# A change to a kernel

A Trainium2 kernel in Tile. Each change is traced through the code before it is run; then its result is given, and at the end why.

## The inputs

From the reference program:

~~~python
kernel_name = 'mk_decoder_preln_d1_seqx_r4_6cbac6'
~~~

The reference program's inputs, by name, type and shape:

~~~text
x: float32 [4, 512, 256]
ctx_1024: float32 [4, 1601, 256]
mask_BxSxS2_bk1: bool [4, 512, 1601]
L0_attn_W_in: float32 [1024, 256]
L0_attn_W_conv: float32 [512, 1, 4]
L0_attn_b_conv: float32 [512]
L0_attn_W_x: float32 [32, 512]
L0_attn_W_dt: float32 [512, 512]
L0_attn_b_dt: float32 [512]
L0_attn_W_out: float32 [256, 512]
L0_attn_A_log: float32 [512, 16]
L0_attn_D: float32 [512]
L0_xattn_Wq: float32 [256, 256]
L0_xattn_bq: float32 [256]
L0_xattn_Wk: float32 [256, 256]
L0_xattn_bk: float32 [256]
L0_xattn_Wv: float32 [256, 256]
L0_xattn_bv: float32 [256]
L0_xattn_Wo: float32 [256, 256]
L0_xattn_bo: float32 [256]
L0_ffn_Wg: float32 [8, 256]
L0_ffn_W1: float32 [8, 704, 256]
L0_ffn_W2: float32 [8, 704, 256]
L0_ffn_W3: float32 [8, 256, 704]
~~~

## The kernel

This version passes the check below.

~~~python
from contextlib import ExitStack
import concourse.bass as bass
import concourse.tile as tile
from concourse import mybir
from concourse.bass import IndirectOffsetOnAxis
F32 = mybir.dt.float32
FPR = mybir.dt.float32r
BF = mybir.dt.bfloat16
U8 = mybir.dt.uint8
I32 = mybir.dt.int32
U32 = mybir.dt.uint32
AF = mybir.ActivationFunctionType
ALU = mybir.AluOpType
AX = mybir.AxisListType
PSUM = bass.MemoryType.PSUM
DRAM = bass.MemoryType.DRAM
MULT, ADD, SUB, MAX, MIN = ALU.mult, ALU.add, ALU.subtract, ALU.max, ALU.min
NB, S, D, DI, NS = 4, 512, 256, 512, 16
CK, WIN = 1601, 512
NE, H = 8, 704
T = NB * S
CAP, NTL = 640, 5
XGR = 2048
ROW = D + 2
EPS = 1e-5
NEG = -1.0e9
C_BCONV, C_WCONV, C_ALOG, C_D, C_BDT, C_BQ, C_BK, C_BV, C_END = 0, 4, 20, 84, 88, 92, 94, 96, 98
def body(tc, x, ctx, mask, small, bo, winT, wdtT, wxB, woutT, wqT, wkT, wv, woT, wgT, w12, w3, out):
    nc = tc.nc
    V, G, A, P, SP = nc.vector, nc.gpsimd, nc.scalar, nc.tensor, nc.sync
    main = ExitStack()
    dp = main.enter_context(tc.tile_pool(name="dram", bufs=1, space=DRAM))
    x2d = dp.tile([T, D], F32, name="x2d")
    xg = dp.tile([NE * XGR, ROW], F32, name="xg")
    bd = dp.tile([NB, NS, S], F32, name="bd")
    const = main.enter_context(tc.tile_pool(name="const", bufs=1))
    def ct(shape, dt, name):
        return const.tile(shape, dt, tag=name, name=name)
    phF, phS = ExitStack(), ExitStack()
    sb = phF.enter_context(tc.tile_pool(name="sb", bufs=1, side="right"))
    ss = phS.enter_context(tc.tile_pool(name="ss", bufs=1, side="left"))
    psm = phF.enter_context(tc.tile_pool(name="psm", bufs=3, space=PSUM))
    pst = phF.enter_context(tc.tile_pool(name="pst", bufs=2, space=PSUM))
    psb = phS.enter_context(tc.tile_pool(name="psb", bufs=3, space=PSUM))
    def wt(shape, name, pool=ss):
        return pool.tile(shape, F32, tag=name, name=name)
    A.preload_act_table_set("natural_log_exp_and_others")
    xt, xf = {}, {}
    def load_x(b, to, name):
        to[b] = sb.tile([128, 4, D], F32, tag="xt", bufs=3, name=f"{name}{b}")
        SP.dma_start(to[b], x[b * S:(b + 1) * S, :].rearrange("(c p) d -> p c d", p=128))
    load_x(0, xt, "xa")
    sm = ct([128, C_END], F32, "sm")
    SP.dma_start(sm, small)
    w_in0 = ss.tile([128, 4, 2, 128], F32, tag="a", bufs=4, name="w_in0")
    SP.dma_start(w_in0, winT[0:4].rearrange("j p c m -> p j c m"))
    w_xB = wt([128, 4, 16], "w_xB")
    SP.dma_start(w_xB, wxB)
    w_dt0 = ss.tile([128, 4, 4, 128], F32, tag="a", bufs=4, name="w_dt0")
    SP.dma_start(w_dt0, wdtT.rearrange("j p c m -> p j c m"))
    w_out = wt([128, 4, D], "w_out", sb)
    w_q = ct([128, 2, D], F32, "w_q")
    w_k = ct([128, 2, D], F32, "w_k")
    w_g = ct([128, 2, NE], F32, "w_g")
    ident = ct([128, 128], F32, "ident")
    G.memset(ident, 1.0)
    G.affine_select(ident, ident, [[-1, 128]], ALU.is_equal, 0.0, base=0, channel_multiplier=1)
    half = ct([128, 4], F32, "half")
    G.memset(half, -0.5)
    negA = ct([128, 4, NS], F32, "negA")
    A.activation(negA.rearrange("p a b -> p (a b)"), sm[:, C_ALOG:C_ALOG + 64], AF.Exp)
    V.tensor_scalar(negA.rearrange("p a b -> p (a b)"), negA.rearrange("p a b -> p (a b)"), -1.0, None, MULT)
    flags = ct([128, 24], F32, "flags")
    G.memset(flags, 0.0)
    ones_bf = ct([128, 128], BF, "ones_bf")
    G.memset(ones_bf, 1.0)
    tri_bf = ct([128, 128], BF, "tri_bf")
    G.affine_select(tri_bf, ones_bf, [[1, 128]], ALU.is_gt, 0.0, base=0, channel_multiplier=-1)
    negi_bf = ct([128, 128], BF, "negi_bf")
    G.memset(negi_bf, NEG)
    G.affine_select(negi_bf, negi_bf, [[-1, 128]], ALU.is_equal, 0.0, base=0, channel_multiplier=1)
    iota8 = ct([128, 8], F32, "iota8")
    G.iota(iota8, [[1, 8]], base=0, channel_multiplier=0, allow_small_or_imprecise_dtypes=True)
    base8 = ct([128, 8], F32, "base8")
    G.iota(base8, [[XGR, 8]], base=0, channel_multiplier=0, allow_small_or_imprecise_dtypes=True)
    tokid = ct([128, 16], I32, "tokid")
    G.iota(tokid, [[128, 16]], base=0, channel_multiplier=1)
    kc1 = ct([128, 13], F32, "kc1")
    G.iota(kc1, [[-128, 13]], base=2048, channel_multiplier=-1, allow_small_or_imprecise_dtypes=True)
    kc2 = ct([128, 13], F32, "kc2")
    G.iota(kc2, [[128, 13]], base=1, channel_multiplier=1, allow_small_or_imprecise_dtypes=True)
    macc = ct([128, NE], BF, "macc")
    G.memset(macc, 0.0)
    wvo = ct([128, 2, D], F32, "wvo")
    bob = ct([128, D], F32, "bob")
    def cp(eng, o, i):
        if eng == "a":
            A.activation(o, i, AF.Identity)
        elif eng == "v":
            V.tensor_copy(o, i)
        else:
            G.tensor_copy(o, i)
    def mm_ps(name):
        return psm.tile([128, 512], F32, tag="mm", name=name)
    def tp_ps(name):
        return pst.tile([128, 512], F32, tag="tp", name=name)
    def prefill():
        fill = ss.tile([128, NTL, ROW], F32, tag="u", bufs=2, name="fill")
        G.memset(fill, 0.0)
        for j in range(NTL):
            G.iota(fill[:, j, D + 1:D + 2].bitcast(I32), [[0, 1]], base=T + j * 128, channel_multiplier=1)
        for e in range(NE):
            SP.dma_start(xg[e * XGR:e * XGR + CAP, :].rearrange("(j p) d -> p j d", p=128), fill)
        SP.dma_start(out[T:T + CAP, :].rearrange("(j p) d -> p j d", p=128), fill[:, :, 0:D])
    def prep_w():
        wvt = sb.tile([128, 2, D], F32, tag="fx", bufs=5, name="wvt")
        SP.dma_start(wvt, wv)
        wot = sb.tile([128, 2, D], F32, tag="fx", bufs=5, name="wot")
        SP.dma_start(wot, woT)
        bor = sb.tile([1, D], F32, tag="bor", name="bor")
        SP.dma_start(bor, bo)
        onesr = sb.tile([1, 128], F32, tag="onesr", name="onesr")
        G.memset(onesr, 1.0)
        ps = mm_ps("ps_wvo")
        for j in range(2):
            for c in range(2):
                P.matmul(ps[:, j * D:(j + 1) * D], wvt[:, c, j * 128:(j + 1) * 128], wot[:, c, :],
                         start=c == 0, stop=c == 1)
        cp("v", wvo.rearrange("p a b -> p (a b)"), ps)
        bvb = sb.tile([128, 2, 128], F32, tag="p", bufs=2, name="bvb")
        for c in range(2):
            V.tensor_copy(bvb[:, c, :], sm[:, C_BV + c:C_BV + c + 1].to_broadcast([128, 128]))
        ps = mm_ps("ps_bo")
        for c in range(2):
            P.matmul(ps[:, 0:D], bvb[:, c, :], wot[:, c, :], start=c == 0, stop=False)
        P.matmul(ps[:, 0:D], onesr, bor, start=False, stop=True)
        cp("v", bob, ps[:, 0:D])
    def rstd_of(var, n):
        t = sb.tile([128, n], F32, tag=f"rs{n}", bufs=3, name="rs")
        V.tensor_scalar(t, var, EPS, None, ADD)
        r = sb.tile([128, n], F32, tag=f"rr{n}", bufs=3, name="rr")
        G.tensor_tensor(r, t, half[:, 0:n], ALU.pow)
        return r
    def stats(mv, src):
        st = sb.tile([128, 6], F32, tag="st", bufs=3, name="st")
        V.bn_stats(st, src)
        V.bn_aggr(mv, st)
    st8 = {}
    ZHOLD = True
    def a_steps(b, part="A"):
        d = st8.setdefault(b, {})
        xn = {}
        def s_ln():
            mv = sb.tile([128, 4, 2], F32, tag="mv2", bufs=2, name=f"mv1{b}")
            for tt in range(4):
                stats(mv[:, tt, :], xt[b][:, tt, :])
            r = rstd_of(mv[:, :, 1], 4)
            for tt in range(4):
                xn[tt] = sb.tile([128, D], F32, tag="xn", bufs=4, name=f"xn{b}_{tt}")
                V.tensor_scalar(xn[tt], xt[b][:, tt, :], mv[:, tt, 0:1], r[:, tt:tt + 1], SUB, MULT)
        def s_tp():
            d["xnT"] = sb.tile([128, 2, S], F32, tag="fx", bufs=5, name=f"xnT{b}")
            for c in range(2):
                ps = tp_ps(f"ps_xnT{b}{c}")
                for tt in range(4):
                    P.transpose(ps[:, tt * 128:(tt + 1) * 128], xn[tt][:, c * 128:(c + 1) * 128], ident)
                cp("a" if c else "v", d["xnT"][:, c, :], ps)
        def s_in(j):
            def f():
                if j == 0:
                    d["xs"] = ss.tile([128, 4, S], F32, tag="xs", bufs=1, name=f"xs{b}")
                if j == 4:
                    d["sr"] = ss.tile([128, 4, S], F32, tag="sr", bufs=1, name=f"sr{b}")
                if b == 0 and j < 4:
                    w_in = w_in0[:, j]
                else:
                    w_in = ss.tile([128, 2, 128], F32, tag="w_in", bufs=3, name=f"w_in{b}{j}")
                    SP.dma_start(w_in, winT[j])
                ps = mm_ps(f"ps_in{b}{j}")
                for c in range(2):
                    P.matmul(ps, w_in[:, c, :], d["xnT"][:, c, :], start=c == 0, stop=c == 1)
                if j >= 4:
                    cp("a", d["sr"][:, j - 4, :], ps)
                else:
                    o = d["xs"][:, j, :]
                    w = C_WCONV + 4 * j
                    A.activation(o, ps, AF.Identity, bias=sm[:, C_BCONV + j:C_BCONV + j + 1], scale=sm[:, w + 3:w + 4])
                    for s in range(1, 4):
                        V.scalar_tensor_tensor(o[:, s:], ps[:, 0:S - s], sm[:, w + 3 - s:w + 4 - s], o[:, s:], MULT, ADD)
            return f
        def s_silu():
            for t in ([d["xs"]] if b < NB else []) + ([st8[b - 1]["sr"]] if b else []):
                f = t.rearrange("p a b -> p (a b)")
                A.activation(f, f, AF.Silu)
            tc.keep_in_program_order(A.preload_act_table_set("natural_log_exp_and_others"))
        def s_B():
            ps = mm_ps(f"ps_B{b}")
            for k in range(4):
                P.matmul(ps[0:NS, :], w_xB[:, k, :], d["xs"][:, k, :], start=k == 0, stop=k == 3)
            bT = ss.tile([NS, S], F32, tag="bT", bufs=1, name=f"bT{b}")
            cp("v", bT, ps[0:NS, :])
            SP.dma_start(bd[b], bT)
            d["B"] = ss.tile([128, 4, NS], F32, tag="B", bufs=2, name=f"B{b}")
            ps = tp_ps(f"ps_Bt{b}")
            for tt in range(4):
                P.transpose(ps[:, tt * NS:(tt + 1) * NS], bT[:, tt * 128:(tt + 1) * 128], ident[0:NS, 0:NS])
            cp("v", d["B"].rearrange("p a b -> p (a b)"), ps[:, 0:64])
        def s_dt(h):
            def f():
                if h == 0:
                    d["dt"] = ss.tile([128, 4, S], F32, tag="dt", bufs=2, name=f"dt{b}")
                    d["u"] = ss.tile([128, 4, S], F32, tag="u", bufs=2, name=f"u{b}")
                for i in range(2):
                    j = 2 * h + i
                    if b == 0:
                        w_dt = w_dt0[:, j]
                    else:
                        w_dt = ss.tile([128, 4, 128], F32, tag="w_dt", bufs=2, name=f"w_dt{b}{j}")
                        SP.dma_start(w_dt, wdtT[j])
                    ps = mm_ps(f"ps_dt{b}{j}")
                    for k in range(4):
                        P.matmul(ps, w_dt[:, k, :], d["xs"][:, k, :], start=k == 0, stop=k == 3)
                    bj = sm[:, C_BDT + j:C_BDT + j + 1]
                    V.tensor_scalar(d["dt"][:, j, :], ps, bj, 40.0, ADD, MIN)
                    if ZHOLD:
                        d[f"psz{j}"] = ps
                    else:
                        A.activation(d["u"][:, j, :], ps, AF.Identity, bias=bj)
            return f
        def s_sp(h):
            def f():
                z = d["u"][:, 2 * h:2 * h + 2, :].rearrange("p a b -> p (a b)")
                t = d["dt"][:, 2 * h:2 * h + 2, :].rearrange("p a b -> p (a b)")
                xs = d["xs"][:, 2 * h:2 * h + 2, :].rearrange("p a b -> p (a b)")
                A.activation(t, t, AF.Exp)
                A.activation(t, t, AF.Ln, bias=1.0)
                if ZHOLD:
                    for j in (2 * h, 2 * h + 1):
                        o = d["dt"][:, j, :]
                        V.scalar_tensor_tensor(o, d[f"psz{j}"], sm[:, C_BDT + j:C_BDT + j + 1], o, ADD, MAX)
                else:
                    V.tensor_tensor(t, t, z, MAX)
                V.tensor_tensor(z, t, xs, MULT)
            return f
        def s_uT(h):
            def f():
                if h == 0:
                    d["uT"] = ss.tile([128, 4, DI], F32, tag="uT", bufs=1, name=f"uT{b}")
                for q in range(2):
                    ps = tp_ps(f"ps_uT{b}{h}{q}")
                    for i in range(2):
                        for j in range(2):
                            tt = 2 * q + i
                            P.transpose(ps[:, (2 * i + j) * 128:(2 * i + j + 1) * 128], d["u"][:, 2 * h + j, tt * 128:(tt + 1) * 128], ident)
                    cp("a" if q else "v", d["uT"][:, 2 * q:2 * q + 2, h * 256:(h + 1) * 256], ps.rearrange("p (a b) -> p a b", a=2))
            return f
        if part == "R":
            return [s_in(j) for j in range(4, 8)]
        if b == NB:
            return [s_silu]
        return [s_ln, s_tp] + [s_in(j) for j in range(4)] + [s_silu, s_B] + [
            s_dt(0), s_sp(0), s_dt(1), s_sp(1), s_uT(0), s_uT(1)]
    PATHS = ["BABBABBABBBBBBBB"] * 3 + ["BABABABABABABABA"]
    BENG = "a"
    cnt = [0]
    S1N = 5
    ACC = "dddddddddddddddd"
    def s_n(b, n):
        d = st8[b]
        if n == S1N:
            a = d["S1"] = ss.tile([128, 4, S], F32, tag="S1", bufs=1, name=f"S1{b}")
        else:
            a = ss.tile([128, 4, S], F32, tag="a", bufs=4, name=f"a{b}_{n}")
        if PATHS[b][n] == "A":
            for j in range(4):
                A.activation(a[:, j, :], d["dt"][:, j, :], AF.Exp, scale=negA[:, j, n:n + 1])
            bt = []
            for tt in range(4):
                t = ss.tile([128, DI], F32, tag="bt", bufs=4, name=f"bt{b}_{n}_{tt}")
                eng = BENG[cnt[0] % len(BENG)]
                cnt[0] += 1
                sc = d["B"][:, tt, n:n + 1]
                if eng == "a":
                    A.activation(t, d["uT"][:, tt, :], AF.Copy, scale=sc)
                elif eng == "g":
                    G.tensor_scalar(t, d["uT"][:, tt, :], sc, 1.0, MULT, MULT)
                else:
                    V.tensor_scalar(t, d["uT"][:, tt, :], sc, None, MULT)
                bt.append(t)
            for j in range(4):
                ps = psb.tile([128, 512], F32, tag="b", name=f"ps_b{b}_{n}_{j}")
                for tt in range(4):
                    P.transpose(ps[:, tt * 128:(tt + 1) * 128], bt[tt][:, j * 128:(j + 1) * 128], ident)
                V.tensor_tensor_scan(a[:, j, :], a[:, j, :], ps, 0.0, MULT, ADD)
        else:
            bb = ss.tile([128, S], F32, tag="bb", bufs=2, name=f"bb{b}_{n}")
            SP.dma_start(bb, bd[b, n:n + 1, :].partition_broadcast(128))
            G.tensor_tensor(a, d["u"], bb.unsqueeze(1).to_broadcast([128, 4, S]), MULT)
            for j in range(4):
                ps = psb.tile([128, 512], F32, tag="b", name=f"ps_b{b}_{n}_{j}")
                A.activation(ps, d["dt"][:, j, :], AF.Exp, scale=negA[:, j, n:n + 1])
                V.tensor_tensor_scan(a[:, j, :], ps, a[:, j, :], 0.0, MULT, ADD)
        if n == 0:
            d["S"] = ss.tile([128, 4, S], F32, tag="S", bufs=2, name=f"S{b}")
            for j in range(4):
                V.scalar_tensor_tensor(d["S"][:, j, :], d["xs"][:, j, :], sm[:, C_D + j:C_D + j + 1], a[:, j, :], MULT, ADD)
        else:
            def flat(t):
                return t.rearrange("p a b -> p (a b)")
            def acc(eng, o, i):
                if eng == "d":
                    G.dma_start(o, i, accum_op=ADD)
                else:
                    {"g": G, "v": V}[eng].tensor_tensor(o, o, i, ADD)
            if n != S1N:
                acc(ACC[n], flat(d["S1" if n % 2 and n > S1N else "S"]), flat(a))
            if n == NS - 1 and b < NB - 1:
                acc("d", flat(d["S"]), flat(d["S1"]))
    k0 = []
    def windows():
        cs = sb.tile([128, NB, 13], F32, tag="cs", name="cs")
        for b in range(NB):
            mk = ss.tile([128, 4, CK + 3], U8, tag="a", bufs=4, name=f"mk{b}")
            G.memset(mk[:, :, CK:], 1)
            SP.dma_start(mk[:, :, 0:CK], mask[b * S:(b + 1) * S, :].rearrange("(c p) k -> p c k", p=128))
            mi = mk.bitcast(I32)
            for i, j in ((0, 1), (2, 3), (0, 2)):
                V.tensor_tensor(mi[:, i, :], mi[:, i, :], mi[:, j, :], ALU.bitwise_and)
            mb = ss.tile([128, 13 * 128], BF, tag="a", bufs=4, name=f"mb{b}")
            G.memset(mb[:, CK:], 1.0)
            A.activation(mb[:, 0:CK], mk[:, 0, 0:CK], AF.Copy)
            ps = tp_ps(f"ps_cnt{b}")
            for kc in range(13):
                P.matmul(ps[:, kc:kc + 1], mb[:, kc * 128:(kc + 1) * 128], ones_bf[:, 0:1], start=True, stop=True)
            V.tensor_copy(cs[:, b, :], ps[:, 0:13])
        t = sb.tile([128, 2, NB, 13], F32, tag="kt", name="kt")
        for i, kc in enumerate((kc1, kc2)):
            V.scalar_tensor_tensor(t[:, i, :, :], cs, 127.5, kc.unsqueeze(1).to_broadcast([128, NB, 13]), ALU.is_lt, MULT)
        m = sb.tile([128, 2 * NB], F32, tag="km", name="km")
        V.tensor_reduce(m, t.rearrange("p a b c -> p (a b) c"), AX.X, MAX)
        r = sb.tile([1, 4, NB], F32, tag="kr", name="kr")
        for h in range(2):
            ps = tp_ps(f"ps_k{h}")
            for i in range(NB):
                P.transpose(ps[0:1, i * 128:(i + 1) * 128], m[:, h * NB + i:h * NB + i + 1], ident)
            V.tensor_reduce(r[:, h, :], ps[0:1, :].rearrange("p (a b) -> p a b", a=NB), AX.X, MAX)
        V.tensor_scalar(r[:, 2, :], r[:, 0, :], -1.0, 2048.0, MULT, ADD)
        V.tensor_scalar(r[:, 2, :], r[:, 2, :], float(CK - WIN), None, MIN)
        V.tensor_tensor(r[:, 3, :], r[:, 1, :], r[:, 2, :], SUB)
        V.tensor_scalar(flags[0:1, 0:NB], r[:, 3, :], WIN + 0.5, None, ALU.is_gt)
        ki = sb.tile([1, NB], I32, tag="ki", name="ki")
        V.tensor_copy(ki, r[:, 2, :])
        for b in range(NB):
            k0.append(nc.values_load(ki[0:1, b:b + 1], min_val=0, max_val=CK - WIN,
                                     engines=[mybir.EngineType.SP, mybir.EngineType.Pool]))
    def k_steps(b):
        L = []
        d = st8.setdefault(b, {})
        def s_win():
            d["cx"] = sb.tile([128, 4, D], F32, tag="fx", bufs=5, name=f"cx{b}")
            SP.dma_start(d["cx"], ctx[b, bass.ds(k0[b], WIN), :].rearrange("(c p) d -> p c d", p=128))
            d["mw"] = sb.tile([128, 4, WIN], BF, tag="mw", name=f"mw{b}")
            G.dma_start(d["mw"], mask[b * S:(b + 1) * S, bass.ds(k0[b], WIN)].rearrange("(c p) k -> p c k", p=128))
        def s_cT():
            d["cxT"] = sb.tile([128, 2, WIN], F32, tag="fx", bufs=5, name=f"cxT{b}")
            for c in range(2):
                ps = tp_ps(f"ps_cxT{b}{c}")
                for kc in range(4):
                    P.transpose(ps[:, kc * 128:(kc + 1) * 128], d["cx"][:, kc, c * 128:(c + 1) * 128], ident)
                cp("a" if c else "v", d["cxT"][:, c, :], ps)
        def s_K(j):
            def f():
                if j == 0:
                    d["KT"] = sb.tile([128, 2, WIN], F32, tag="KT", name=f"KT{b}")
                ps = mm_ps(f"ps_K{b}{j}")
                for c in range(2):
                    P.matmul(ps, w_k[:, c, j * 128:(j + 1) * 128], d["cxT"][:, c, :], start=c == 0, stop=c == 1)
                A.activation(d["KT"][:, j, :], ps, AF.Identity, bias=sm[:, C_BK + j:C_BK + j + 1])
            return f
        def s_V(h):
            def f():
                if h == 0:
                    d["VT"] = sb.tile([128, 4, D], F32, tag="VT", name=f"VT{b}")
                ps = mm_ps(f"ps_V{b}{h}")
                for i in range(2):
                    kc = 2 * h + i
                    for c in range(2):
                        P.matmul(ps[:, i * D:(i + 1) * D], d["cxT"][:, c, kc * 128:(kc + 1) * 128], wvo[:, c, :],
                                 start=c == 0, stop=c == 1)
                V.tensor_tensor(d["VT"][:, 2 * h:2 * h + 2, :], ps.rearrange("p (a b) -> p a b", a=2),
                                bob.unsqueeze(1).to_broadcast([128, 2, D]), ADD)
            return f
        L += [s_win, s_cT] + [s_K(0), s_K(1), s_V(0), s_V(1)]
        return L
    def f_steps(b):
        L = []
        d = st8[b]
        def s_y(j):
            def f():
                if b == NB - 1:
                    V.tensor_tensor(d["S"][:, j, :], d["S"][:, j, :], d["S1"][:, j, :], ADD)
                V.tensor_tensor(d["S"][:, j, :], d["S"][:, j, :], d["sr"][:, j, :], MULT)
            return f
        def s_out(tt):
            def f():
                if tt == 0:
                    d["mv2"] = sb.tile([128, 4, 2], F32, tag="mv2", bufs=2, name=f"mv2{b}")
                ps = mm_ps(f"ps_out{b}{tt}")
                for j in range(4):
                    P.matmul(ps[:, 0:D], d["S"][:, j, tt * 128:(tt + 1) * 128], w_out[:, j, :], start=j == 0, stop=j == 3)
                x2 = xf[b][:, tt, :]
                V.tensor_tensor(x2, ps[:, 0:D], x2, ADD)
                r0 = b * S + tt * 128
                SP.dma_start(x2d[r0:r0 + 128, :], x2)
                stats(d["mv2"][:, tt, :], x2)
            return f
        def s_ln2():
            r = rstd_of(d["mv2"][:, :, 1], 4)
            for tt in range(4):
                d[f"x2n{tt}"] = sb.tile([128, D], F32, tag="xn", bufs=4, name=f"x2n{b}{tt}")
                V.tensor_scalar(d[f"x2n{tt}"], xf[b][:, tt, :], d["mv2"][:, tt, 0:1], r[:, tt:tt + 1], SUB, MULT)
        def s_tp():
            d["x2T"] = sb.tile([128, 2, S], F32, tag="fx", bufs=5, name=f"x2T{b}")
            for c in range(2):
                ps = tp_ps(f"ps_x2T{b}{c}")
                for tt in range(4):
                    P.transpose(ps[:, tt * 128:(tt + 1) * 128], d[f"x2n{tt}"][:, c * 128:(c + 1) * 128], ident)
                cp("a" if c else "v", d["x2T"][:, c, :], ps)
        def s_Q(j):
            def f():
                if j == 0:
                    d["QT"] = sb.tile([128, 2, S], F32, tag="fx", bufs=5, name=f"QT{b}")
                ps = mm_ps(f"ps_Q{b}{j}")
                for c in range(2):
                    P.matmul(ps, w_q[:, c, j * 128:(j + 1) * 128], d["x2T"][:, c, :], start=c == 0, stop=c == 1)
                A.activation(d["QT"][:, j, :], ps, AF.Identity, bias=sm[:, C_BQ + j:C_BQ + j + 1])
            return f
        def s_sc(qt):
            def f():
                ps = mm_ps(f"ps_s{b}{qt}")
                for c in range(2):
                    P.matmul(ps, d["QT"][:, c, qt * 128:(qt + 1) * 128], d["KT"][:, c, :], start=c == 0, stop=False)
                P.matmul(ps, negi_bf, d["mw"][:, qt, :], start=False, stop=True)
                nm = d[f"nm{qt}"] = sb.tile([128, 3], F32, tag="nm", bufs=4, name=f"nm{b}{qt}")
                V.tensor_reduce(nm[:, 0:1], ps, AX.X, MAX, negate=True)
                V.tensor_scalar(flags[:, 4 + 4 * b + qt:5 + 4 * b + qt], nm[:, 0:1], 5e8, None, ALU.is_gt)
                p = d[f"p{qt}"] = sb.tile([128, WIN], F32, tag="p", bufs=2, name=f"p{b}{qt}")
                A.activation(p, ps, AF.Exp, bias=nm[:, 0:1], accum_out=nm[:, 1:2])
                V.reciprocal(nm[:, 2:3], nm[:, 1:2])
            return f
        def s_av(qt):
            def f():
                p, nm = d[f"p{qt}"], d[f"nm{qt}"]
                pp = tp_ps(f"ps_p{b}{qt}")
                for kc in range(4):
                    P.transpose(pp[:, kc * 128:(kc + 1) * 128], p[:, kc * 128:(kc + 1) * 128], ident)
                pT = sb.tile([128, WIN], F32, tag="pT", bufs=2, name=f"pT{b}{qt}")
                cp("a", pT, pp)
                po = mm_ps(f"ps_o{b}{qt}")
                for kc in range(4):
                    P.matmul(po[:, 0:D], pT[:, kc * 128:(kc + 1) * 128], d["VT"][:, kc, :], start=kc == 0, stop=kc == 3)
                x3 = sb.tile([128, D], F32, tag="x3", bufs=2, name=f"x3{b}{qt}")
                V.scalar_tensor_tensor(x3, po[:, 0:D], nm[:, 2:3], xf[b][:, qt, :], MULT, ADD)
                r0 = b * S + qt * 128
                SP.dma_start(out[r0:r0 + 128, :], x3)
                d[f"x3{qt}"] = x3
                if qt % 2 == 0:
                    d["mv3"] = sb.tile([128, 2, 2], F32, tag="mv3", bufs=2, name=f"mv3{b}{qt}")
                stats(d["mv3"][:, qt % 2, :], x3)
            return f
        def s_rows(g):
            def f():
                r = rstd_of(d["mv3"][:, :, 1], 2)
                rows = sb.tile([128, 2, 2, ROW], F32, tag="rows", bufs=2, name=f"rows{b}{g}")
                d["rows"] = rows
                pg = tp_ps(f"ps_g{b}{g}")
                for i in range(2):
                    qt = 2 * g + i
                    V.tensor_scalar(rows[:, i, :, 0:D], d[f"x3{qt}"].unsqueeze(1).to_broadcast([128, 2, D]),
                                    d["mv3"][:, i, 0:1], r[:, i:i + 1], SUB, MULT)
                    pt = tp_ps(f"ps_x3T{b}{qt}")
                    for c in range(2):
                        P.transpose(pt[:, c * 128:(c + 1) * 128], rows[:, i, 0, c * 128:(c + 1) * 128], ident)
                    xT = sb.tile([128, 2, 128], F32, tag="xT", bufs=2, name=f"xT{b}{qt}")
                    cp("a", xT.rearrange("p a b -> p (a b)"), pt[:, 0:256])
                    for c in range(2):
                        P.matmul(pg[:, i * NE:(i + 1) * NE], xT[:, c, :], w_g[:, c, :], start=c == 0, stop=c == 1)
                sc = sb.tile([128, 2, NE], F32, tag="sc", bufs=2, name=f"sc{b}{g}")
                V.tensor_copy(sc.rearrange("p a b -> p (a b)"), pg[:, 0:2 * NE])
                d["sc"] = sc
            return f
        def s_route(g):
            def f():
                sc, rows = d["sc"], d["rows"]
                mx = sb.tile([128, 2, 8], F32, tag="mx", bufs=2, name=f"mx{b}{g}")
                ix = sb.tile([128, 2, 8], U32, tag="ix", bufs=2, name=f"ix{b}{g}")
                for i in range(2):
                    V.max(mx[:, i, :], sc[:, i, :])
                    V.max_index(ix[:, i, :], mx[:, i, :], sc[:, i, :])
                ixf = sb.tile([128, 2, 2], F32, tag="ixf", bufs=2, name=f"ixf{b}{g}")
                V.tensor_copy(ixf, ix[:, :, 0:2])
                oh = sb.tile([128, 4, NE], F32, tag="oh", bufs=2, name=f"oh{b}{g}")
                V.tensor_tensor(oh, iota8.unsqueeze(1).to_broadcast([128, 4, NE]),
                                ixf.rearrange("p a b -> p (a b)").unsqueeze(2).to_broadcast([128, 4, NE]), ALU.is_equal)
                oh4 = oh.rearrange("p (a b) e -> p a b e", a=2)
                m = sb.tile([128, 2, NE], BF, tag="m", bufs=2, name=f"m{b}{g}")
                V.tensor_tensor(m, oh4[:, :, 0, :], oh4[:, :, 1, :], ADD)
                pr = tp_ps(f"ps_r{b}{g}")
                for i in range(2):
                    o = pr[:, i * NE:(i + 1) * NE]
                    P.matmul(o, tri_bf, m[:, i, :], start=True, stop=False)
                    P.matmul(o, ones_bf, macc, start=False, stop=i == 0)
                    if i:
                        P.matmul(o, ones_bf, m[:, 0, :], start=False, stop=True)
                for i in range(2):
                    V.tensor_tensor(macc, macc, m[:, i, :], ADD)
                rk = sb.tile([128, 2, NE], F32, tag="rk", bufs=2, name=f"rk{b}{g}")
                V.tensor_tensor(rk, pr[:, 0:2 * NE].rearrange("p (a e) -> p a e", a=2),
                                base8.unsqueeze(1).to_broadcast([128, 2, NE]), ADD)
                V.tensor_tensor(oh4, oh4, rk.unsqueeze(2).to_broadcast([128, 2, 2, NE]), MULT)
                sl = sb.tile([128, 4], F32, tag="sl", bufs=2, name=f"sl{b}{g}")
                V.tensor_reduce(sl, oh, AX.X, ADD)
                si = sb.tile([128, 4], U32, tag="si", bufs=2, name=f"si{b}{g}")
                V.tensor_copy(si, sl)
                t0 = 4 * b + 2 * g
                V.tensor_copy(rows[:, :, :, D], mx[:, :, 0:2])
                V.tensor_copy(rows[:, :, :, D + 1].bitcast(I32), tokid[:, t0:t0 + 2].unsqueeze(2).to_broadcast([128, 2, 2]))
                for i in range(2):
                    for k in range(2):
                        n = 2 * i + k
                        ins = G.indirect_dma_start(xg[:, :], IndirectOffsetOnAxis(ap=si[:, n:n + 1], axis=0), rows[:, i, k, :], None)
                        tc.declare_no_dep(ins.ins, group="xg", reason="the rows differ")
                        tc.add_to_no_dep_group("xg", ins.ins)
            return f
        L += [s_y(j) for j in range(4)] + [s_out(t) for t in range(4)] + [s_ln2, s_tp, s_Q(0), s_Q(1)]
        L += [s_sc(0), s_sc(1), s_av(0), s_sc(2), s_av(1), s_rows(0), s_sc(3), s_route(0), s_av(2), s_av(3), s_rows(1), s_route(1)]
        return L
    for f in a_steps(0):
        f()
    windows()
    load_x(1, xt, "xa")
    prep_w()
    for t, a in ((w_k, wkT), (w_q, wqT), (w_out, woutT), (w_g, wgT)):
        SP.dma_start(t, a)
    TURNS = {"R": (0.0, 3.0), "F": (4.0, 13.0), "A": (1.0, 9.0), "k": (9.0, 10.0), "K": (13.0, 15.0)}
    TURNS3 = {"R": (0.0, 3.0), "F": (0.0, 9.0), "A": (3.0, 4.0), "k": (6.0, 7.0), "K": (9.0, 12.0)}
    for b in range(NB):
        if b > 0:
            load_x(b - 1, xf, "xf")
        if b == 0:
            prefill()
        elif b + 1 < NB:
            load_x(b + 1, xt, "xa")
        tn = TURNS if b + 1 < NB else TURNS3
        lists = []
        if b > 0:
            F = f_steps(b - 1)
            for f in F[0:4]:
                f()
            lists.append((F[4:], *tn["F"]))
        lists.append((a_steps(b, "R"), *tn["R"]))
        lists.append((a_steps(b + 1), *tn["A"]))
        K = k_steps(b)
        lists += [(K[0:1], *tn["k"]), (K[1:], *tn["K"])]
        side = sorted(((t0 + (t1 - t0) * i / len(L), k, i, f) for k, (L, t0, t1) in enumerate(lists) for i, f in enumerate(L)),
                      key=lambda v: v[:3])
        for n in range(NS):
            s_n(b, n)
            while side and side[0][0] <= n:
                side.pop(0)[3]()
        for v in side:
            v[3]()
    load_x(NB - 1, xf, "xf")
    F = f_steps(NB - 1)
    for f in F[0:8]:
        f()
    phS.close()
    mo = ExitStack()
    mw = mo.enter_context(tc.tile_pool(name="mw", bufs=1, side="left"))
    for f in F[8:]:
        f()
    ps = tp_ps("ps_tot")
    P.matmul(ps[:, 0:NE], ones_bf, macc, start=True, stop=True)
    tot = sb.tile([128, NE], F32, tag="tot", name="tot")
    V.tensor_scalar(tot, ps[:, 0:NE], CAP + 0.5, None, ALU.is_gt)
    V.tensor_reduce(flags[:, 20:21], tot, AX.X, MAX)
    fm = sb.tile([128, 1], F32, tag="fm", name="fm")
    V.tensor_reduce(fm, flags, AX.X, MAX)
    ps = tp_ps("ps_fl")
    P.transpose(ps[0:1, 0:128], fm, ident)
    bad_f = ct([1, 1], F32, "bad_f")
    V.tensor_reduce(bad_f, ps[0:1, 0:128], AX.X, MAX)
    bad_i = ct([1, 1], I32, "bad_i")
    V.tensor_copy(bad_i, bad_f)
    HT = CAP // 2
    def split(hi, lo, src):
        A.activation(hi, src, AF.Copy)
        V.tensor_tensor(lo, src, hi.bitcast(F32), SUB)
    def load_w(e):
        wa = mw.tile([128, 2, 2 * H], F32, tag="wa", bufs=2, name=f"wa{e}")
        for c in range(2):
            SP.dma_start(wa[:, c, :], w12[e, :, c, :])
        wb = mw.tile([128, 6, D], F32, tag="wb", bufs=2, name=f"wb{e}")
        SP.dma_start(wb, w3[e])
        return wa, wb
    def load_x_rows(e):
        xr = mx_.tile([128, NTL, ROW], F32, tag="xr", bufs=2, name=f"xr{e}")
        SP.dma_start(xr, xg[e * XGR:e * XGR + CAP, :].rearrange("(j p) d -> p j d", p=128))
        return xr
    ld, lx, pr = {}, {}, {}
    def prep_steps(e):
        d = pr[e] = {}
        def s_wa(c, h):
            def f():
                if c == 0 and h == 0:
                    d["wah"] = mw.tile([128, 2, 2 * H], FPR, tag="wah", bufs=2, name=f"wah{e}")
                    d["wal"] = mw.tile([128, 2, 2 * H], FPR, tag="wal", bufs=2, name=f"wal{e}")
                cs = slice(h * 768, min(2 * H, h * 768 + 768))
                split(d["wah"][:, c, cs], d["wal"][:, c, cs], ld[e][0][:, c, cs])
            return f
        def s_wb(h):
            def f():
                if h == 0:
                    d["wbh"] = mw.tile([128, 6, D], FPR, tag="wbh", bufs=2, name=f"wbh{e}")
                    d["wbl"] = mw.tile([128, 6, D], FPR, tag="wbl", bufs=2, name=f"wbl{e}")
                hs = slice(h * 3, h * 3 + 3)
                split(d["wbh"][:, hs, :], d["wbl"][:, hs, :], ld[e][1][:, hs, :])
            return f
        def s_x(j):
            def f():
                if j == 0:
                    d["xh"] = mx_.tile([128, 2, CAP], FPR, tag="xh", bufs=2, name=f"xh{e}")
                    d["xl"] = mx_.tile([128, 2, CAP], FPR, tag="xl", bufs=2, name=f"xl{e}")
                xr = lx[e]
                ps = py.tile([128, 512], F32, tag="y", name=f"ps_xe{e}{j}")
                for c in range(2):
                    P.transpose(ps[:, c * 128:(c + 1) * 128], xr[:, j, c * 128:(c + 1) * 128], ident)
                pv = ps[:, 0:256].rearrange("p (a b) -> p a b", a=2)
                cs = slice(j * 128, (j + 1) * 128)
                A.activation(d["xh"][:, :, cs], pv, AF.Copy)
                V.tensor_tensor(d["xl"][:, :, cs], pv, d["xh"][:, :, cs].bitcast(F32), SUB)
            return f
        W = [s_wa(0, 0), s_wa(1, 0), s_wa(0, 1), s_wa(1, 1), s_wb(0), s_wb(1)]
        X = [s_x(j) for j in range(NTL)]
        return W, X
    def three(ps, d, cols):
        k = 0
        for c in range(2):
            for w, xx in (("wah", "xh"), ("wah", "xl"), ("wal", "xh")):
                for h in range(2):
                    P.matmul(ps[:, h, 0:HT], d[w][:, c, cols], d[xx][:, c, h * HT:(h + 1) * HT], start=k == 0, stop=k == 5)
                k += 1
    def v2(ap):
        return ap.rearrange("p (a b) -> p a b", a=2)
    def expert_steps(e):
        L = []
        d = pr[e]
        def s_h(hc):
            def f():
                if hc == 0:
                    d["gh"] = mx_.tile([128, 6, CAP], FPR, tag="gh", bufs=1, name=f"gh{e}")
                    d["gl"] = mx_.tile([128, 6, CAP], FPR, tag="gl", bufs=1, name=f"gl{e}")
                gh, gl = d["gh"], d["gl"]
                pg_ = pg.tile([128, 2, 512], F32, tag="g", name=f"ps_g{e}{hc}")
                three(pg_, d, slice(hc * 256, hc * 256 + 128))
                sg = mx_.tile([128, CAP], F32, tag="sg", bufs=2, name=f"sg{e}{hc}")
                g = mx_.tile([128, CAP], F32, tag="gg", bufs=2, name=f"gg{e}{hc}")
                if hc < 5:
                    pu = pg.tile([128, 2, 512], F32, tag="g", name=f"ps_u{e}{hc}")
                    three(pu, d, slice(hc * 256 + 128, hc * 256 + 256))
                    A.activation(v2(sg), pg_[:, :, 0:HT], AF.Silu)
                    V.tensor_tensor(v2(g), pu[:, :, 0:HT], v2(sg), MULT)
                    A.activation(gh[:, hc, :], g, AF.Copy)
                    V.tensor_tensor(gl[:, hc, :], g, gh[:, hc, :].bitcast(F32), SUB)
                else:
                    A.activation(v2(sg)[0:64], pg_[0:64, :, 0:HT], AF.Silu)
                    V.tensor_tensor(v2(g)[0:64], pg_[64:128, :, 0:HT], v2(sg)[0:64], MULT)
                    A.activation(gh[0:64, hc, :], g[0:64, :], AF.Copy)
                    V.tensor_tensor(gh[64:128, hc, :], g[0:64, :], gh[0:64, hc, :].bitcast(F32), SUB)
            return f
        def s_y(j):
            def f():
                gh, gl, wbh, wbl, xr = d["gh"], d["gl"], d["wbh"], d["wbl"], lx[e]
                ps = py.tile([128, 512], F32, tag="y", name=f"ps_y{e}{j}")
                cs = slice(j * 128, (j + 1) * 128)
                k = 0
                for hc in range(5):
                    for gg, ww in ((gh, wbh), (gh, wbl), (gl, wbh)):
                        P.matmul(ps[:, 0:D], gg[:, hc, cs], ww[:, hc, :], start=k == 0, stop=False)
                        k += 1
                P.matmul(ps[:, 0:D], gh[:, 5, cs], wbh[:, 5, :], start=False, stop=False)
                P.matmul(ps[:, 0:D], gh[0:64, 5, cs], wbl[0:64, 5, :], start=False, stop=True)
                y = mx_.tile([128, D], F32, tag="y", bufs=6, name=f"y{e}{j}")
                V.tensor_scalar(y, ps[:, 0:D], xr[:, j, D:D + 1], None, MULT)
                i = G.indirect_dma_start(out[:, :], IndirectOffsetOnAxis(ap=xr[:, j, D + 1:D + 2].bitcast(U32), axis=0), y, None,
                                         compute_op=ADD, bounds_check=T + CAP - 1, oob_is_err=True)
                tc.declare_no_dep(i.ins, group=f"y{e}", reason="the rows of one expert differ")
                tc.add_to_no_dep_group(f"y{e}", i.ins)
            return f
        return [s_h(h) for h in range(6)] + [s_y(j) for j in range(NTL)]
    steps = {}
    for e in range(2):
        ld[e] = load_w(e)
        steps[e] = prep_steps(e)
        for f in steps[e][0]:
            f()
    phF.close()
    mx_ = mo.enter_context(tc.tile_pool(name="mx", bufs=1, side="left"))
    pg = mo.enter_context(tc.tile_pool(name="pg", bufs=3, space=PSUM))
    py = mo.enter_context(tc.tile_pool(name="py", bufs=2, space=PSUM))
    lx[0], lx[1] = load_x_rows(0), load_x_rows(1)
    for f in steps[0][1]:
        f()
    for e in range(NE):
        L = expert_steps(e)
        M = list(steps[e + 1][1]) if e + 1 < NE else []
        if e + 2 < NE:
            steps[e + 2] = prep_steps(e + 2)
            M2 = steps[e + 2][0]
            ld[e + 2] = load_w(e + 2)
        else:
            M2 = []
        q = sorted([(k / len(M), 0, k, f) for k, f in enumerate(M)] + [(0.3 + k / len(M2), 1, k, f) for k, f in enumerate(M2)],
                   key=lambda v: v[:3])
        for k, f in enumerate(L):
            f()
            while q and q[0][0] <= (k + 1) / len(L):
                q.pop(0)[3]()
        for v in q:
            v[3]()
        if e + 2 < NE:
            lx[e + 2] = load_x_rows(e + 2)
    mo.close()
    def general():
        with tc.tile_pool(name="gk", bufs=1) as gk, tc.tile_pool(name="gs", bufs=2) as gs, \
                tc.tile_pool(name="gpm", bufs=4, space=PSUM) as gpm, tc.tile_pool(name="gpt", bufs=2, space=PSUM) as gpt:
            KC = 13
            def norm(dst, src):
                st = gs.tile([128, 6], F32, tag="st", name="st")
                V.bn_stats(st, src)
                mv = gs.tile([128, 2], F32, tag="mv", name="mv")
                V.bn_aggr(mv, st)
                t = gs.tile([128, 2], F32, tag="t", name="t")
                V.tensor_scalar(t[:, 0:1], mv[:, 1:2], EPS, None, ADD)
                G.tensor_tensor(t[:, 1:2], t[:, 0:1], half[:, 0:1], ALU.pow)
                V.tensor_scalar(dst, src, mv[:, 0:1], t[:, 1:2], SUB, MULT)
            def turn(dst, src, n):
                ps = gpt.tile([128, 512], F32, tag="tp", name="tp")
                for c in range(n):
                    P.transpose(ps[:, c * 128:(c + 1) * 128], src[:, c * 128:(c + 1) * 128], ident)
                A.activation(dst, ps[:, 0:n * 128], AF.Copy)
            for b in range(NB):
                cx = gk.tile([128, KC, D], F32, tag="cx", name="cx")
                G.memset(cx[:, 12, :], 0.0)
                SP.dma_start(cx[:, 0:12, :], ctx[b, 0:1536, :].rearrange("(c p) d -> p c d", p=128))
                SP.dma_start(cx[0:CK - 1536, 12, :], ctx[b, 1536:CK, :])
                cxT = gk.tile([128, 2, KC * 128], F32, tag="cxT", name="cxT")
                for kc in range(KC):
                    ps = gpt.tile([128, 512], F32, tag="tp", name="tp")
                    for c in range(2):
                        P.transpose(ps[:, c * 128:(c + 1) * 128], cx[:, kc, c * 128:(c + 1) * 128], ident)
                    A.activation(cxT[:, :, kc * 128:(kc + 1) * 128], ps[:, 0:256].rearrange("p (a b) -> p a b", a=2), AF.Copy)
                KT = gk.tile([128, 2, KC * 128], F32, tag="KT", name="KT")
                VT = gk.tile([128, KC, D], F32, tag="VT", name="VT")
                for j in range(2):
                    for k in range(0, KC * 128, 416):
                        ps = gpm.tile([128, 512], F32, tag="mm", name="mm")
                        for c in range(2):
                            P.matmul(ps[:, 0:416], w_k[:, c, j * 128:(j + 1) * 128], cxT[:, c, k:k + 416], start=c == 0, stop=c == 1)
                        A.activation(KT[:, j, k:k + 416], ps[:, 0:416], AF.Identity, bias=sm[:, C_BK + j:C_BK + j + 1])
                for kc in range(KC):
                    ps = gpm.tile([128, 512], F32, tag="mm", name="mm")
                    for c in range(2):
                        P.matmul(ps[:, 0:D], cxT[:, c, kc * 128:(kc + 1) * 128], wvo[:, c, :], start=c == 0, stop=c == 1)
                    V.tensor_tensor(VT[:, kc, :], ps[:, 0:D], bob, ADD)
                with tc.For_i(0, S, 128) as i:
                    x2 = gs.tile([128, D], F32, tag="x2", name="x2")
                    SP.dma_start(x2, x2d[bass.ds(i + b * S, 128), :])
                    mk = gs.tile([128, CK], U8, tag="mk", name="mk")
                    SP.dma_start(mk, mask[bass.ds(i + b * S, 128), :])
                    xn = gs.tile([128, D], F32, tag="xn", name="xn")
                    norm(xn, x2)
                    xT = gs.tile([128, 2, 128], F32, tag="xT", name="xT")
                    turn(xT.rearrange("p a b -> p (a b)"), xn, 2)
                    QT = gs.tile([128, 2, 128], F32, tag="QT", name="QT")
                    for j in range(2):
                        ps = gpm.tile([128, 512], F32, tag="mm", name="mm")
                        for c in range(2):
                            P.matmul(ps[:, 0:128], w_q[:, c, j * 128:(j + 1) * 128], xT[:, c, :], start=c == 0, stop=c == 1)
                        A.activation(QT[:, j, :], ps[:, 0:128], AF.Identity, bias=sm[:, C_BQ + j:C_BQ + j + 1])
                    nmk = gk.tile([128, CK], F32, tag="nmk", name="nmk")
                    V.tensor_scalar(nmk, mk, -1.0, 1.0, MULT, ADD)
                    s = gk.tile([128, KC * 128], F32, tag="s", name="s")
                    for k in range(0, CK, 512):
                        w = min(512, CK - k)
                        ps = gpm.tile([128, 512], F32, tag="mm", name="mm")
                        for c in range(2):
                            P.matmul(ps[:, 0:w], QT[:, c, :], KT[:, c, k:k + w], start=c == 0, stop=c == 1)
                        V.tensor_tensor(s[:, k:k + w], ps[:, 0:w], nmk[:, k:k + w], MULT)
                        V.scalar_tensor_tensor(s[:, k:k + w], mk[:, k:k + w], NEG, s[:, k:k + w], MULT, ADD)
                    nm = gs.tile([128, 3], F32, tag="nm", name="nm")
                    V.tensor_reduce(nm[:, 0:1], s[:, 0:CK], AX.X, MAX, negate=True)
                    A.activation(s[:, 0:CK], s[:, 0:CK], AF.Exp, bias=nm[:, 0:1], accum_out=nm[:, 1:2])
                    G.memset(s[:, CK:], 0.0)
                    V.reciprocal(nm[:, 2:3], nm[:, 1:2])
                    pT = gk.tile([128, KC, 128], F32, tag="pT", name="pT")
                    for k in range(0, KC, 4):
                        w = min(4, KC - k)
                        turn(pT[:, k:k + w, :].rearrange("p a b -> p (a b)"), s[:, k * 128:(k + w) * 128], w)
                    po = gpm.tile([128, 512], F32, tag="mm", name="po")
                    for kc in range(KC):
                        P.matmul(po[:, 0:D], pT[:, kc, :], VT[:, kc, :], start=kc == 0, stop=kc == KC - 1)
                    acc = gs.tile([128, D], F32, tag="acc", name="acc")
                    V.scalar_tensor_tensor(acc, po[:, 0:D], nm[:, 2:3], x2, MULT, ADD)
                    x3n = gs.tile([128, D], F32, tag="xn", name="x3n")
                    norm(x3n, acc)
                    x3T = gs.tile([128, 2, 128], F32, tag="xT", name="x3T")
                    turn(x3T.rearrange("p a b -> p (a b)"), x3n, 2)
                    ps = gpm.tile([128, 512], F32, tag="mm", name="mm")
                    for c in range(2):
                        P.matmul(ps[:, 0:NE], x3T[:, c, :], w_g[:, c, :], start=c == 0, stop=c == 1)
                    sc = gs.tile([128, NE], F32, tag="sc", name="sc")
                    V.tensor_copy(sc, ps[:, 0:NE])
                    mx = gs.tile([128, 8], F32, tag="mx", name="mx")
                    V.max(mx, sc)
                    ix = gs.tile([128, 8], U32, tag="ix", name="ix")
                    V.max_index(ix, mx, sc)
                    ixf = gs.tile([128, 2], F32, tag="ixf", name="ixf")
                    V.tensor_copy(ixf, ix[:, 0:2])
                    wd = gs.tile([128, NE], F32, tag="wd", name="wd")
                    w1 = gs.tile([128, NE], F32, tag="w1", name="w1")
                    V.tensor_scalar(wd, iota8, ixf[:, 0:1], mx[:, 0:1], ALU.is_equal, MULT)
                    V.tensor_scalar(w1, iota8, ixf[:, 1:2], mx[:, 1:2], ALU.is_equal, MULT)
                    V.tensor_tensor(wd, wd, w1, ADD)
                    for e in range(NE):
                        wa = gs.tile([128, 2, 2 * H], F32, tag="wa", name="wa")
                        SP.dma_start(wa, w12[e])
                        wb = gs.tile([128, 6, D], F32, tag="wb", name="wb")
                        SP.dma_start(wb, w3[e])
                        py = gpt.tile([128, 512], F32, tag="y", bufs=1, name="py")
                        for hc in range(6):
                            n = 128 if hc < 5 else 64
                            pp = gpm.tile([128, 512], F32, tag="mm", name="pp")
                            for c in range(2):
                                P.matmul(pp[:, 0:128], wa[:, c, hc * 256:hc * 256 + 128], x3T[:, c, :], start=c == 0, stop=c == 1)
                            if hc < 5:
                                pu = gpm.tile([128, 512], F32, tag="mm", name="pu")
                                for c in range(2):
                                    P.matmul(pu[:, 0:128], wa[:, c, hc * 256 + 128:hc * 256 + 256], x3T[:, c, :], start=c == 0, stop=c == 1)
                                up = pu[:, 0:128]
                            else:
                                up = pp[64:128, 0:128]
                            g = gs.tile([128, 128], F32, tag="g", name="g")
                            A.activation(g[0:n, :], pp[0:n, 0:128], AF.Silu)
                            V.tensor_tensor(g[0:n, :], up, g[0:n, :], MULT)
                            P.matmul(py[:, 0:D], g[0:n, :], wb[0:n, hc, :], start=hc == 0, stop=hc == 5)
                        V.scalar_tensor_tensor(acc, py[:, 0:D], wd[:, e:e + 1], acc, MULT, ADD)
                    SP.dma_start(out[bass.ds(i + b * S, 128), :], acc)
    bad = nc.values_load(bad_i[0:1, 0:1], min_val=0, max_val=1)
    with tc.If(bad != 0):
        general()
    main.close()
def layout(i):
    import numpy as np
    def pm(a, n):
        return np.ascontiguousarray(a.reshape(n, 128, -1).transpose(1, 0, 2))
    def col(v):
        return v.reshape(-1, 128).T
    small = np.concatenate([
        col(i["L0_attn_b_conv"]),
        i["L0_attn_W_conv"].reshape(4, 128, 4).transpose(1, 0, 2).reshape(128, 16),
        i["L0_attn_A_log"].reshape(4, 128, 16).transpose(1, 0, 2).reshape(128, 64),
        col(i["L0_attn_D"]), col(i["L0_attn_b_dt"]), col(i["L0_xattn_bq"]), col(i["L0_xattn_bk"]), col(i["L0_xattn_bv"]),
    ], axis=1)
    w1, w2 = i["L0_ffn_W1"].transpose(0, 2, 1), i["L0_ffn_W2"].transpose(0, 2, 1)
    both = np.concatenate([np.concatenate([w1[:, :, h:h + 128], w2[:, :, h:h + 128]], axis=2) for h in range(0, H, 128)], axis=2)
    w12 = np.ascontiguousarray(both.reshape(8, 2, 128, 2 * H).transpose(0, 2, 1, 3))
    w3 = i["L0_ffn_W3"].transpose(0, 2, 1)
    w3 = np.concatenate([w3, w3[:, 640:704]], axis=1).reshape(8, 6, 128, D).transpose(0, 2, 1, 3)
    return {
        "x": np.ascontiguousarray(i["x"].reshape(T, D)),
        "ctx": np.ascontiguousarray(i["ctx_1024"]),
        "mask": np.ascontiguousarray(i["mask_BxSxS2_bk1"].reshape(T, CK)),
        "small": np.ascontiguousarray(small),
        "bo": i["L0_xattn_bo"].reshape(1, D),
        "winT": np.ascontiguousarray(i["L0_attn_W_in"].reshape(8, 128, 2, 128).transpose(0, 3, 2, 1)),
        "wdtT": np.ascontiguousarray(i["L0_attn_W_dt"].reshape(4, 128, 4, 128).transpose(0, 3, 2, 1)),
        "wxB": pm(i["L0_attn_W_x"][16:32].T, 4), "woutT": pm(i["L0_attn_W_out"].T, 4),
        "wqT": pm(i["L0_xattn_Wq"].T, 2), "wkT": pm(i["L0_xattn_Wk"].T, 2),
        "wv": pm(i["L0_xattn_Wv"], 2), "woT": pm(i["L0_xattn_Wo"].T, 2), "wgT": pm(i["L0_ffn_Wg"].T, 2),
        "w12": w12, "w3": np.ascontiguousarray(w3),
    }
def kernel(**inputs):
    import numpy as np
    import concourse.bacc as bacc
    from concourse.bass_utils import run_bass_kernel_spmd
    nc = bacc.Bacc("TRN2", target_bir_lowering=False, num_devices=1, dynamic_dma_scratch_size=4096)
    arrays = layout({k: np.asarray(v) for k, v in inputs.items()})
    args = {n: nc.dram_tensor(n, a.shape, mybir.dt.from_np(a.dtype), kind="ExternalInput").ap() for n, a in arrays.items()}
    out = nc.dram_tensor("out", (T + CAP, D), F32, kind="ExternalOutput").ap()
    with tile.TileContext(nc, schedule_with_timeline_sim=True) as tc:
        body(tc, out=out, **args)
    r = run_bass_kernel_spmd(nc, [arrays], core_ids=[0])
    return r.results[0]["out"][:T].reshape(NB, S, D)
~~~

## The check

Each version is built for the chip and then run in the instruction-level simulator with its race detector on. The run must end, and the outputs must be finite and agree with the reference within bounds. A version can fail by a data race, a semaphore race, a deadlock, NaN or inf, wrong values, a read of memory that it has not written, or a refusal by the build. The simulator fills memory that was never written with NaN and refuses most reads of bytes that still belong to an earlier tile. Tile gives a tile its slot at its first write; tiles of one tag take their slots in the order in which the code first writes them, while other ready work may be reordered; a deadlock over slots is found when the kernel is built.

## Change 1, to the kernel above

~~~diff
--- before.py
+++ after.py
@@ -542,8 +542,8 @@
     prep_w()
     for t, a in ((w_k, wkT), (w_q, wqT), (w_out, woutT), (w_g, wgT)):
         SP.dma_start(t, a)
-    TURNS = {"R": (0.0, 3.0), "F": (4.0, 13.0), "A": (1.0, 9.0), "k": (9.0, 10.0), "K": (13.0, 15.0)}
-    TURNS3 = {"R": (0.0, 3.0), "F": (0.0, 9.0), "A": (3.0, 4.0), "k": (6.0, 7.0), "K": (9.0, 12.0)}
+    TURNS = {"R": (0.0, 8.0), "F": (0.0, 11.0), "A": (0.5, 10.0), "k": (-1.0, 0.0), "K": (0.0, 4.0)}
+    TURNS3 = {"R": (0.0, 7.0), "F": (0.0, 9.0), "A": (7.0, 8.0), "k": (-1.0, 0.0), "K": (0.0, 4.0), "k3": (9.0, 10.0), "K3": (10.0, 14.0)}
     for b in range(NB):
         if b > 0:
             load_x(b - 1, xf, "xf")
@@ -560,8 +560,12 @@
             lists.append((F[4:], *tn["F"]))
         lists.append((a_steps(b, "R"), *tn["R"]))
         lists.append((a_steps(b + 1), *tn["A"]))
-        K = k_steps(b)
-        lists += [(K[0:1], *tn["k"]), (K[1:], *tn["K"])]
+        if b > 0:
+            K = k_steps(b - 1)
+            lists += [(K[0:1], *tn["k"]), (K[1:], *tn["K"])]
+        if b == NB - 1:
+            K = k_steps(b)
+            lists += [(K[0:1], *tn["k3"]), (K[1:], *tn["K3"])]
         side = sorted(((t0 + (t1 - t0) * i / len(L), k, i, f) for k, (L, t0, t1) in enumerate(lists) for i, f in enumerate(L)),
                       key=lambda v: v[:3])
         for n in range(NS):
~~~

### Trace

1. Hunk by hunk.
 - `TURNS` and `TURNS3`: new start/end turns for lists R, F, A, k, K. `TURNS3` also gains `k3`, `K3`. These decide the order in which step closures run, and so the order of writes to tags `sr`, `xs`, `fx`, `mm`, `tp`, `mw`, `KT`, `VT`.
 - Loop hunk: `k_steps(b - 1)` now runs in iteration b for b > 0, and `k_steps(b)` also runs in iteration 3 under `k3`/`K3`. This touches `cx`, `mw`, `cxT`, `KT`, `VT` and `k0[b]`.

2. The moved attention preparation. In iteration 1, `s_win` for batch 0 has turn -1. The K list has 5 entries over 0..4: `s_cT` 0, `s_K(0)` 0.8, `s_K(1)` 1.6, `s_V(0)` 2.4, `s_V(1)` 3.2. `F[4:]` has 4+4+12 = 20 entries over 0..11, step 0.55: `s_ln2` 2.2, `s_tp` 2.75, `s_Q(0)` 3.3, `s_Q(1)` 3.85, `s_sc(0)` 4.4, `s_av(0)` 5.5. `KT` and `mw` exist before 4.4 and `VT` before 5.5. `k0` is filled by `windows()` before the loop. Names and writers are in order.

3. Iteration 3 runs K twice. `TURNS3["F"]` is (0, 9), step 0.45, so its last entry is at 8.55. `k3` starts at 9.0 and `K3` at 10.0. The one-slot tags `mw`, `KT`, `VT` are rewritten for batch 3 only after every batch-2 read has been issued. Batch 3's own F runs after the loop. Keys `k3`/`K3` are read only when `b == NB - 1`, which selects `TURNS3`.

4. Tag `fx`, five slots. Can iteration 1 starve? Live around turn 3.3: `xnT1` (R reads it until turn 6), `cxT0` until `s_V(1)` at 3.2, `xnT2`, `x2T0`, then `QT0`. `cx0` ends at turn 0. At most five live together, and slots come from a free pool, so each new tile finds a slot without waiting for a later step.

5. Tag `mm`, three banks. `s_dt(h)` holds two banks through `d[f"psz{j}"]` until `s_sp(h)`. Any step falling between takes one bank and evacuates it within itself. The third bank suffices.

6. R against A. Does the gate `sr` have all four rows before Silu reads it? The writer is `s_in(j)` for j = 4..7: `cp("a", d["sr"][:, j - 4, :], ps)`, in list R of iteration b. The reader is `s_silu` of `a_steps(b + 1)`, via `([st8[b - 1]["sr"]] if b else [])`, which from iteration b means batch b's `sr`. It applies `A.activation(f, f, AF.Silu)` to all 4×512 columns.
 R's four entries under (0, 8) sit at 0, 2, 4, 6. A has 14 entries: `s_ln`, `s_tp`, four `s_in`, `s_silu` (index 6), `s_B`, four dt/sp, two `s_uT`. Under (0.5, 10.0) Silu has turn 0.5 + 9.5·6/14 = 4.57.
 The previous turns gave R's last entry 2.25 and Silu 1 + 8·6/14 = 4.43, the safe order.

7. Run iteration 0. `s_n(0, 0)` pops `s_in(4)`; n = 2 pops `s_in(5)`; n = 4 pops `s_in(6)`; n = 5 pops `s_silu` (4.57); n = 6 pops `s_in(7)`. When Silu is traced, `sr0` has rows 0, 1, 2, and row 3 has no writer. Dependencies come from program order: the later row-3 write becomes a write after Silu's read, so scheduling cannot place it first. `sr` has one slot under its own tag, and `sr0` is its first tile, so nothing of this tile has filled columns 1536..2047 of each partition.

8. Iterations 1 and 2 repeat the order with the same turns. There row 3's bytes are left from the preceding `sr` tile of that single slot. In iteration 3, `TURNS3` gives R 0, 1.75, 3.5, 5.25 and Silu 7.0, which is correct.

9. What would follow if the read went through: `s_in(7)` overwrites row 3 with raw projection values that never meet Silu, and `s_y(3)` multiplies by them. The output for batches 0 to 2 would be finite but wrong. That comes later than the read itself.

10. Weighing. Steps 2 to 5 close. Step 7 is certain on every schedule: Silu consumes a quarter of `sr0` that was never written. It is met in iteration 0, ahead of the stale reads and the wrong values. It could also surface as NaN on the way, since such memory is filled with NaN. The forecast is a failure by a read of unwritten memory.

Verdict before the run: it reads memory that it has not written, or goes out of bounds (chance of passing: 3 in 100).

### Result

The version read memory that it had not written, or went out of bounds.

~~~text
RuntimeError: Attempt to read data for sbuf tensor sr0_499 (id: 71) accessed memory that's partially uninitialized
~~~

## Trying a fix

Step 7 found this fault: the message's `sr0_499` is the single-slot `sr0`, whose columns for j = 7 lack a writer when Silu reads at turn 4.57. The new R span (0.0, 8.0) sets it off. The repair must put R's fourth entry before Silu in `TURNS`; `TURNS3` already does.

~~~diff
--- before.py
+++ after.py
@@ -543,5 +543,5 @@
     for t, a in ((w_k, wkT), (w_q, wqT), (w_out, woutT), (w_g, wgT)):
         SP.dma_start(t, a)
-    TURNS = {"R": (0.0, 8.0), "F": (0.0, 11.0), "A": (0.5, 10.0), "k": (-1.0, 0.0), "K": (0.0, 4.0)}
+    TURNS = {"R": (0.0, 6.0), "F": (0.0, 11.0), "A": (0.5, 10.0), "k": (-1.0, 0.0), "K": (0.0, 4.0)}
     TURNS3 = {"R": (0.0, 7.0), "F": (0.0, 9.0), "A": (7.0, 8.0), "k": (-1.0, 0.0), "K": (0.0, 4.0), "k3": (9.0, 10.0), "K3": (10.0, 14.0)}
     for b in range(NB):
~~~

R's entries become 0, 1.5, 3 and 4.5. Both 4.5 and Silu's 4.57 are popped at n = 5, but the sorted list puts `s_in(7)` first, so all four rows exist. No tile or byte is added. `xnT1` ends earlier, and `QT0` at 3.3 still follows `s_V(1)` at 3.2, so `fx` peaks at five. The remaining risk is a fault in the moved K lists or the `mm` order that the first failure hid; the counts speak against it. Chance of passing: 88 in 100.

The patched version passed the check.

The run confirms that the patch cures the fault: `s_in(7)` at 4.5 is called ahead of Silu at 4.57, and the moved K lists pass with it. It does not show what a chip does, since the patched version was not run on one. The count of `fx` before the run was one too high: in the order of the calls `cxT0` has its last read at 3.2, so with `QT0` at 3.3 four tiles are live (`xnT1`, `xnT2`, `x2T0`, `QT0`), and the peak is four of the five slots. Given up is R's spread to 8.0. A later start for A in `TURNS` is another place to mend, untested.

## Why change 1 failed

Memory that was never written may as a rule not be read: the check states it. The calls of the step closures set program order, and with it which write a read depends on, so each row's writer has to be called before a reader of the whole tile.

Before the change the turns protected these lines: R's last entry at 2.25, Silu at 4.43.

A chip would be harmed too, by the code (not run): `s_y(3)` multiplies by values that never passed Silu, for batches 0 to 2.

The trace in hindsight. Step 7 decided it and holds: the popping order of iteration 0 leaves one row of the tile without a writer.

Step 10 left open that NaN might surface instead; the simulator refused the read itself. The patched version keeps the moved K lists and the F turns and differs only in R's end turn in `TURNS`, so its run bears out steps 2 to 5 on the `KT`/`VT`/`mw` order, the `fx` slots and the `mm` banks, except where R's later turns enter: `s_in(7)` at 6, between `s_dt(0)` at 5.93 and `s_sp(0)` at 6.61, was not run to the end. The later effects in steps 8 and 9, the stale row 3 and the wrong outputs, were not run; the patched version has neither, since row 3 is now written at 4.5.

To carry over. When step lists are rescheduled by fractional turns, compute the turn of each producer's last entry and of the consumer inside the other list, here R's `s_in(7)` against A's `s_silu`, since dependencies follow the order in which the closures are called.
